# A change to a kernel

A Trainium2 kernel in raw Bass. Each change is traced through the code before it is run; then its result is given, and at the end why.

## The inputs

From the reference program:

~~~python
kernel_name = 'mk_macaron_d1_jaxref_r4_2db4b9'
_drawn_inputs = setup_inputs
def setup_inputs(seed: int=0):
    np.random.seed(seed)
    _w = jnp.asarray
    def _L0_attn_setup():
        import jax, jax.numpy as jnp
        import numpy as np
        import math
        DIM = 256
        ATTN_DIM = 256
        B, S = (2, 1024)
        key = jax.random.key(seed)
        k1, k2, k3 = jax.random.split(key, 3)
        x = jax.random.normal(k1, (B, S, DIM), dtype=jnp.float32)
        W_qkv = jax.random.normal(k2, (3 * ATTN_DIM, DIM), dtype=jnp.float32) * (1.0 / math.sqrt(DIM))
        b_qkv = jax.random.normal(k3, (3 * ATTN_DIM,), dtype=jnp.float32) * 0.01
        return {'x': x, 'W_qkv': W_qkv, 'b_qkv': b_qkv}
    _L0_attn_in = _L0_attn_setup()
    def _L0_ffn_setup():
        import jax, jax.numpy as jnp
        import numpy as np
        D_MODEL = 256
        D_FF = 512
        NUM_EXPERTS = 16
        TOP_K = 2
        CAPACITY_FACTOR = 1.25
        BATCH, SEQ = (4, 512)
        key = jax.random.key(seed)
        k0, k1, k2, k3 = jax.random.split(key, 4)
        x = jax.random.normal(k0, (BATCH, SEQ, D_MODEL), jnp.float32)
        gate_w = jax.random.normal(k1, (NUM_EXPERTS, D_MODEL), jnp.float32) / np.float32(np.sqrt(D_MODEL))
        w1 = jax.random.normal(k2, (NUM_EXPERTS, D_MODEL, D_FF), jnp.float32) / np.float32(np.sqrt(D_MODEL))
        w2 = jax.random.normal(k3, (NUM_EXPERTS, D_FF, D_MODEL), jnp.float32) / np.float32(np.sqrt(D_FF))
        return {'x': x, 'gate_w': gate_w, 'w1': w1, 'w2': w2}
    _L0_ffn_in = _L0_ffn_setup()
    _d = {'L0_attn_x': _L0_attn_in['x'], 'L0_attn_W_qkv': _L0_attn_in['W_qkv'], 'L0_attn_b_qkv': _L0_attn_in['b_qkv'], 'L0_ffn_gate_w': _L0_ffn_in['gate_w'], 'L0_ffn_w1': _L0_ffn_in['w1'], 'L0_ffn_w2': _L0_ffn_in['w2']}
    _x0 = _d['L0_attn_x']
    _d['L0_attn_x'] = jax.random.normal(jax.random.fold_in(jax.random.key(seed), 1), (8, 1024, 256), dtype=_x0.dtype)
    del _x0
    return _d
def setup_inputs(seed=0):
    import zlib
    import numpy as np
    out = dict(_drawn_inputs(seed))
    spreads = {}
    factors = {}
    for name, (base, spread) in spreads.items():
        noise = np.random.default_rng([zlib.crc32(name.encode()), seed]).standard_normal(out[name].shape)
        drawn = base * np.exp(spread * noise) if base else spread * noise
        out[name] = jnp.asarray(drawn.astype(out[name].dtype))
    for name, factor in factors.items():
        out[name] = (out[name] * factor).astype(out[name].dtype)
    return out
~~~

## The kernel

This version passes the check below. Parts that the changes do not touch are left out, as marked.

~~~python
from contextlib import ExitStack
import numpy as np
import concourse.bass as bass
from concourse import mybir
F32 = mybir.dt.float32
F32R = mybir.dt.float32r
BF16 = mybir.dt.bfloat16
F16 = mybir.dt.float16
I32 = mybir.dt.int32
U32 = mybir.dt.uint32
ALU = mybir.AluOpType
ACT = mybir.ActivationFunctionType
AX = mybir.AxisListType
P = 128
BATCH, SEQ, D = 8, 1024, 256
T = BATCH * SEQ
E, FF, TOPK = 16, 512, 2
CAP = int(1.25 * T * TOPK / E)
DC = D // P
FC = FF // P
TPC = SEQ // P
HALF = TPC // 2
CHUNKS = T // SEQ
TPE = CAP // P
NST = E * TPE
GRP = 2
GPE = TPE // GRP
# ... lines 28 to 34 stand in the diff
BANK = 512
NSLOT = E * CAP
PICKS = TOPK * TPC
NXG = 10
WIDE = 4
NYO = 5
AHEAD = 7
NYB = 8
assert CAP % P == 0 and TPE % GRP == 0 and PAIR % NXG == 0 and PAIR % NYO == 0
def after(eng, sem, n):
    if not (isinstance(n, int) and n <= 0):
        eng.wait_ge(sem, n)
def stand_alone(eng, s):
    eng.sem_inc(s.stood_alone, 1)
def in_turn(eng, first, last, body):
    body(first)
    with eng.Fori(first + 1, last) as i:
        body(i)
    body(last)
# ... lines 54 to 57 left out
def setup_constants(nc, ctx, s, gate_wT):
    def sb(name, shape, dt):
        return ctx.enter_context(nc.sbuf_tensor(name, shape, dt))
    s.ident = sb("ident", [P, P], F32)
# ... lines 62 to 65 left out
    s.iota_tile = sb("iota_tile", [P, NST], F16)
# ... lines 67 to 72 stand in the diff
    s.minus_half = sb("minus_half", [P, TPC], F32)
# ... lines 74 to 76 left out
    s.chosen_by = sb("chosen_by", [P, E], I32)
    s.gather_idx = sb("gather_idx", [P, NST], U32)
    s.scatter_idx = sb("scatter_idx", [P, NST], U32)
    s.pick_slot = sb("pick_slot", [P, CHUNKS * PICKS], U32)
# ... lines 81 to 83 left out
    s.preloaded = ctx.enter_context(nc.semaphore("preloaded"))
    s.psum = ctx.enter_context(nc.psum_tensor("psum", [P, 8 * BANK], F32))
    tmp = ExitStack()
# ... lines 87 to 92 stand in the diff
    s.constants_ok = ctx.enter_context(nc.semaphore("constants_ok"))
    with nc.Block() as block:
# ... lines 95 to 98 left out
        def _(pool):
# ... lines 100 to 105 stand in the diff
                (s.ident_bf, 1.0, ALU.not_equal, -1, 1),
# ... lines 107 to 112 left out
        def _(dve):
            dve.memset(s.ident[:], 0.0).then_inc(filled, 1)
# ... lines 115 to 118 left out
            dve.memset(s.minus_half[:], -0.5)
# ... lines 120 to 126 stand in the diff
            dve.memset(s.chunk_at[:], 0.0)
            dve.tensor_copy(s.spare[:], spare_i[:]).then_inc(s.constants_ok, 1)
# ... lines 129 to 131 left out
def norm_factors(pool, s, mv, vareps, rstd, shift, sem, c):
# ... lines 133 to 142 left out
class Router:
    CHOSEN = 7
    def __init__(self, nc, ctx, s, name, source, rows, banks, last_banks=None, picks=False):
        def sb(n, shape, dt):
            return ctx.enter_context(nc.sbuf_tensor(f"{name}_{n}", shape, dt))
        def sem(n):
            return s.sems.enter_context(nc.semaphore(f"{name}_{n}"))
        self.nc, self.s, self.source, self.banks, self.last_banks = nc, s, source, banks, last_banks
# ... lines 151 to 157 stand in the diff
        self.vareps = sb("vareps", [P, TPC], F32)
        self.rstd = sb("rstd", [P, TPC], F32)
        self.shift = sb("shift", [P, TPC], F32)
# ... lines 161 to 165 left out
        self.idf = sb("idf", [P, TOPK, TPC], F32)
# ... lines 167 to 169 left out
        self.wt = sb("wt", [P, TOPK, TPC], F32)
# ... lines 171 to 177 stand in the diff
        self.rank_i = sb("rank_i", [P, TOPK, TPC], I32)
        self.high = sb("high", [P, TOPK, TPC], I32)
        self.low = sb("low", [P, TOPK, TPC], I32)
        self.lowf = sb("lowf", [P, TOPK, TPC], F32)
        self.over = sb("over", [P, TOPK, TPC], F32)
# ... lines 183 to 197 stand in the diff
        self.chosen_ok = sem("chosen_ok")
# ... lines 199 to 213 stand in the diff
        banks = self.banks_of(c)
        b = banks[u % len(banks)]
        return self.s.psum[:, b * BANK:(b + 1) * BANK]
    def wait_bank(self, pe, u, c):
        banks = self.banks_of(c)
        if banks is self.last_banks:
            return
# ... lines 221 to 227 stand in the diff
        after(sp, self.normed, (c - 1) * TPC + (h + 1) * HALF)
        sp.dma_start(self.xc[:, h * HALF:(h + 1) * HALF, :], self.half(self.source, c, h)).then_inc(self.x_in[h], 16)
# ... lines 230 to 240 stand in the diff
                dve.wait_ge(self.x_in[j // HALF], c * 16 + 16)
            last = dve.bn_stats(self.stats[:, j, :], self.xc[:, j, :])
# ... lines 243 to 252 left out
    def pool_scale(self, pool, c):
        pool.wait_ge(self.meanvar, c + 1)
        norm_factors(pool, self.s, self.mv, self.vareps, self.rstd, self.shift, self.scaled, c)
    def act_norm(self, act, c, tiles=range(TPC)):
# ... lines 257 to 265 stand in the diff
            pe.wait_ge(self.normed, c * TPC + 2 * u + 2)
            self.wait_bank(pe, u, c)
# ... lines 268 to 274 stand in the diff
            after(act, self.logits, c)
        for u in units:
            act.wait_ge(self.turned, c * 4 + u + 1)
            act.activation(self.xnT[:, :, 2 * u * P:(2 * u + 2) * P],
                           self.bank(u, c).rearrange("p (d t) -> p d t", d=DC), ACT.Copy).then_inc(self.read[u], 1)
# ... lines 280 to 314 left out
        def link(ins):
            self.links += 1
            ins.then_inc(self.chain, 1)
            dve.wait_ge(self.chain, c * self.CHAIN + self.links)
        return link
    def dve_largest(self, dve, c):
        self.links = 0
        link = self.dve_link(dve, c)
# ... lines 323 to 330 left out
    def dve_choose(self, dve, c):
        link = self.dve_link(dve, c)
# ... lines 333 to 339 left out
        link(dve.reciprocal(self.rsum[:], self.sum2[:]))
        if self.picks:
# ... lines 342 to 348 stand in the diff
            self.oh[:].rearrange("p k j e -> p (k j) e"),
            s.iota_e[:].unsqueeze(1).to_broadcast([P, TOPK * TPC, E]),
            self.idf[:].rearrange("p k j -> p (k j)").unsqueeze(2).to_broadcast([P, TOPK * TPC, E]), ALU.is_equal))
        dve.tensor_tensor(self.chosen[:], self.oh[:, 0], self.oh[:, 1], ALU.add).then_inc(self.chosen_ok, 1)
        assert self.links == self.CHOSEN
    def pool_gates(self, pool, c):
        pool.wait_ge(self.chain, c * self.CHAIN + self.CHOSEN)
        pool.tensor_tensor(
            self.gt[:].rearrange("p k j e -> p (k j) e"), self.oh[:].rearrange("p k j e -> p (k j) e"),
# ... lines 358 to 366 stand in the diff
        after(pe, self.carried, c)
        self.wait_bank(pe, 5, c)
        n = TPC * E
        bank = self.bank(5, c)
# ... lines 371 to 377 left out
    def dve_place(self, dve, c):
        link = self.dve_link(dve, c)
# ... lines 380 to 382 left out
        for k in range(TOPK):
            last = dve.tensor_tensor(self.rk[:, k], self.oh[:, k], counts, ALU.mult)
        last.then_inc(self.read[5], 1)
        dve.wait_ge(self.read[5], c + 1)
        with self.nc.allow_low_precision("counts up to TPC per partition, exact in bfloat16"):
            dve.tensor_reduce(self.taken[:], self.chosen[:].rearrange("p j e -> p e j"), AX.X, ALU.add)
        link(dve.tensor_reduce(self.rank[:].rearrange("p k j -> p (k j)"),
# ... lines 390 to 406 stand in the diff
        if 0 in tiles:
            after(dve, self.listed, c)
        for j in tiles:
            dve.tensor_scalar(self.onehot_row[:, j, 0, :], s.iota_tile[:, 0:P], self.lowf[:, 0, j:j + 1],
                              None, ALU.is_equal)
            for k in range(TOPK):
                dve.tensor_scalar(self.onehot_tile[:, j, k, :], s.iota_tile[:], self.tilef[:, k, j:j + 1],
                                  s.token[:, j:j + 1], ALU.is_equal, ALU.mult).then_inc(self.onehots, 1)
    def pool_onehots(self, pool, c):
        pool.wait_ge(self.chain, c * self.CHAIN + self.CHAIN)
        after(pool, self.listed, c)
        stand_alone(pool, self.s)
        for j in range(TPC):
            pool.tensor_scalar(self.onehot_row[:, j, 1, :], self.s.iota_tile[:, 0:P],
                               self.lowf[:, 1, j:j + 1], None, ALU.is_equal).then_inc(self.row_onehots, 1)
    def pe_list(self, pe, c):
        self.wait_bank(pe, 6, c)
        n = TPC * TOPK
        for i in range(n):
            j, k = i // TOPK, i % TOPK
            pe.wait_ge(self.onehots, c * n + i + 1)
            if k == 1:
                pe.wait_ge(self.row_onehots, c * TPC + j + 1)
            last = pe.matmul(self.bank(6, c)[:, 0:NST], self.onehot_row[:, j, k, :], self.onehot_tile[:, j, k, :],
                             start=(i == 0), stop=(i == n - 1))
        last.then_inc(self.listed, 1)
# ... lines 433 to 436 left out
    def dve_list(self, dve, c):
        s = self.s
        dve.wait_ge(self.listed, c + 1)
        found = self.bank(6, c)[:, 0:NST]
        dve.tensor_scalar(self.taken_slot[:], found, 1.0, s.chunk_at[:, 0:1], ALU.min, ALU.mult)
        dve.tensor_tensor(s.slots[:], found, s.slots[:], ALU.add).then_inc(self.read[6], 1)
        dve.wait_ge(self.read[6], c + 1)
# ... lines 444 to 449 stand in the diff
        base = CHUNKS * self.CHAIN
        n = 0
        def link(ins):
            nonlocal n
# ... lines 454 to 461 stand in the diff
        link(dve.scalar_tensor_tensor(tok[:], s.slots[:], -1.0, emp[:], ALU.add, ALU.add))
        dve.tensor_copy(s.scatter_idx[:], tok[:])
        dve.memset(s.carry[:], 0.0)
        dve.memset(s.chunk_at[:], 0.0)
        link(dve.memset(s.slots[:], 0.0))
def route_phase(nc, s, name, source):
    with ExitStack() as ctx:
        r = Router(nc, ctx, s, name, source, s.rows1, banks=list(range(7)), picks=True)
        scratch = [ctx.enter_context(nc.sbuf_tensor(f"{name}_fin{i}", [P, NST], F32)) for i in range(3)]
        spare_zeroed = ctx.enter_context(nc.semaphore(f"{name}_spare_zeroed"))
        end = CHUNKS - 1
# ... lines 473 to 483 left out
                def step(c):
                    if there(c, 2):
                        r.load(sp, c + 2, 0)
                        r.load(sp, c + 2, 1)
                    if there(c, 1):
                        r.store_rows(sp, c + 1)
# ... lines 490 to 508 left out
                def step(c):
                    if there(c, 2):
                        r.pool_scale(pool, c + 2)
                    r.pool_onehots(pool, c)
# ... lines 513 to 517 left out
                def step(c):
                    if there(c, 1):
                        r.act_turn(act, c + 1)
                        r.act_exp(act, c + 1)
                    if there(c, 2):
                        r.act_norm(act, c + 2)
# ... lines 524 to 529 left out
                def step(c):
                    r.dve_largest(dve, c)
                    if not (isinstance(c, int) and c == 0):
                        r.dve_list(dve, c - 1)
                    r.dve_choose(dve, c)
                    if there(c, 2):
                        r.dve_stats(dve, c + 2)
                    r.dve_place(dve, c)
                    r.dve_onehots(dve, c)
# ... lines 539 to 545 left out
                def step(c):
                    if there(c, 1):
                        r.pe_gate_start(pe, c + 1)
                    r.pe_rank(pe, c)
                    if there(c, 1):
                        r.pe_gate_end(pe, c + 1)
                    else:
                        r.pe_count(pe)
                    r.pe_list(pe, c)
# ... lines 555 to 558 left out
def expert_phase(nc, s, name, rows, stream=None):
    with ExitStack() as ctx:
        def sb(n, shape, dt):
            return ctx.enter_context(nc.sbuf_tensor(f"{name}_{n}", shape, dt))
        def sem(n):
            return s.sems.enter_context(nc.semaphore(f"{name}_{n}"))
# ... lines 565 to 571 left out
        xg = [sb(f"xg{i}", [P, GRP, width], F32) for i in range(NXG)]
# ... lines 573 to 575 left out
        hh = [sb(f"hh{i}", [P, FC, GT], F32R) for i in range(2)]
# ... lines 577 to 589 stand in the diff
# ... lines 590 to 595 left out
        scattered = [sem(f"scattered{i}") for i in range(NYO)]
# ... lines 597 to 600 left out
        end = NPAIR - 1
        def ahead(i, j, n, part):
            if j + n < PAIR:
                part(i, j + n)
            elif i is not end:
                part(i + 1, j + n - PAIR)
        with nc.Block() as block:
            @block.sync
            def _(sp):
                def load(e, p):
                    after(sp, w_split, e * 4 - 4)
                    w1 = s.w1[bass.ds(e * D, D), :].rearrange("(c p) f -> p c f", p=P)
# ... lines 613 to 641 stand in the diff
                    b = j % NXG
                    after(pool, weighted, (i * PAIR + j + 1 - NXG) * GRP)
                    stand_alone(pool, s)
                    for t in range(GRP):
                        k = (j % GPE) * GRP + t
                        pool.indirect_dma_start(
                            xg[b][:, t, :], None, rows[:, :],
                            bass.IndirectOffsetOnAxis(gidx[j // GPE][:, k:k + 1], axis=0),
                        ).then_inc(gathered[b], 16)
                def scatter(i, j):
                    b = j % NYO
# ... lines 653 to 662 stand in the diff
                    for q in gathered[w * GPE:(w + 1) * GPE]:
# ... lines 664 to 692 stand in the diff
            def _(pe):
# ... lines 694 to 704 left out
                def small(bank, sem):
                    pe.matmul(bank[:, 0:E], s.ones_bf[:], s.ident_bf[:, 0:E], start=True, stop=True).then_inc(sem, 1)
# ... lines 707 to 713 stand in the diff
                                k = d * GRP + t
                                last = pe.transpose(px[j % 2][:, k * P:(k + 1) * P],
# ... lines 716 to 722 stand in the diff
                def mm_up(i, j):
                    def some(tiles):
                        p, w, n_rows = j % 2, j // GPE, tiles * P
                        pe.wait_ge(x_lo, i * PAIR + j + 1)
# ... lines 727 to 775 left out
                chosen_by = [None, None]
# ... lines 777 to 781 left out
            def _(act):
# ... lines 783 to 787 left out
                def gelu(i, j):
                    p = j % 2
                    for q in range(2):
                        act.wait_ge(up, (i * PAIR + j) * 2 + q + 1)
# ... lines 792 to 795 left out
# ... lines 796 to 802 stand in the diff
                        return
                    after(act, scattered[y], (i * 2 + j // NYO) * 16 * GRP)
                    for t in range(GRP):
                        act.activation(yo[y][:, t, :], po[j % 2][:, t * D:(t + 1) * D], ACT.Copy,
                                       scale=xg[b][:, t, bass.ds(i * 2 + D + w, 1)]).then_inc(weighted, 1)
                def body(i):
# ... lines 809 to 859 left out
def attention_phase(nc, s, name):
    with ExitStack() as ctx:
        def sb(n, shape, dt):
            return ctx.enter_context(nc.sbuf_tensor(f"{name}_{n}", shape, dt))
        def sem(n):
            return s.sems.enter_context(nc.semaphore(f"{name}_{n}"))
# ... lines 866 to 873 left out
        shift = sb("shift", [P, TPC], F32)
# ... lines 875 to 890 left out
# ... lines 891 to 897 stand in the diff
# ... lines 898 to 904 left out
        normed = sem("normed")
# ... lines 906 to 924 left out
        bank = [psum[:, i * BANK:(i + 1) * BANK] for i in range(8)]
# ... lines 926 to 929 left out
        end = BATCH - 1
# ... lines 931 to 944 left out
        def bodies(eng, body):
            for b in range(BATCH):
# ... lines 947 to 954 stand in the diff
                def load_xa(b):
                    after(sp, normed, b * TPC)
                    for h in range(2):
                        after(sp, x1_out[h], b * 16)
                        sp.dma_start(xa[:, h * HALF:(h + 1) * HALF, :], r.half(s.x, b, h)).then_inc(xa_in[h], 16)
# ... lines 960 to 962 left out
                def load_xr(b, h):
                    after(sp, summed, (b - 1) * TPC + (h + 1) * HALF)
                    sp.wait_ge(x1_out[h], b * 16 + 16)
                    sp.dma_start(xr[:, h * HALF:(h + 1) * HALF, :], r.half(s.x1, b, h)).then_inc(xr_in[h], 16)
                def store_x2(b, h):
                    sp.wait_ge(summed, b * TPC + (h + 1) * HALF)
                    sp.dma_start(r.half(s.out, b, h), x2[:, h * HALF:(h + 1) * HALF, :]).then_inc(x2_out[h], 16)
                def body(b):
                    load_xr(b, 1)
# ... lines 972 to 986 stand in the diff
                with nc.allow_non_contiguous_dma("a bias per partition, once"):
# ... lines 988 to 995 left out
                for b in range(1, BATCH):
                    body(b)
# ... lines 998 to 1007 stand in the diff
                    pool.wait_ge(meanvar, b + 1)
                    norm_factors(pool, s, mv, vareps, rstd, shift, scaled, b)
                def bias(b, h):
                    pool.wait_ge(xr_in[h], b * 16 + 16)
                    rows = slice(h * HALF, (h + 1) * HALF)
# ... lines 1013 to 1024 left out
                def body(b):
# ... lines 1026 to 1033 left out
                    else:
# ... lines 1035 to 1041 stand in the diff
                gather_y(0, 1)
                gather_y(1, 0)
                scale(0)
                pool.wait_ge(w_in, 16 * 3)
# ... lines 1046 to 1052 stand in the diff
                    for u in units:
                        pe.wait_ge(normed, b * TPC + 2 * u + 2)
# ... lines 1055 to 1124 left out
                def body(b):
# ... lines 1126 to 1129 left out
                    for i in range(TPC):
                        turn_p(b, i)
                        if routed(b) and i == 5:
# ... lines 1133 to 1140 stand in the diff
                            r.pe_turn(pe, b - 1, [i - 1])
# ... lines 1142 to 1152 left out
                pe.wait_ge(w_ok, 3)
# ... lines 1154 to 1164 stand in the diff
                    if 0 in tiles:
                        act.wait_ge(scaled, b * NORM_STEPS + NORM_STEPS)
                        after(act, x_turned, b * XT)
                    for j in tiles:
                        act.activation(xan[:, j, :], xa[:, j, :], ACT.Identity, bias=shift[:, j:j + 1],
                                       scale=rstd[:, j:j + 1]).then_inc(normed, 1)
# ... lines 1171 to 1240 left out
            def _(dve):
                def combine(b, u):
                    pair = (2 * u, 2 * u + 1)
                    dve.wait_ge(xa_in[u * 2 // HALF], b * 16 + 16)
                    for k in range(TOPK):
                        first = b * PICKS + 4 * u + 2 * k
                        dve.wait_ge(y_in[first % NYB // 2], (first // NYB + 1) * 32)
                        for j in pair:
                            g, at = first + j % 2, b * PICKS + k * TPC + j
                            last = dve.scalar_tensor_tensor(xa[:, j, :], yb[g % NYB][:], s.pick_wt[:, at:at + 1],
# ... lines 1251 to 1319 left out
                def body(b):
                    for u in range(PROJ_V):
                        low_v(b, [u])
# ... lines 1323 to 1338 stand in the diff
                            norm_stats(b + 1, range((i - 3) * HALF, (i - 2) * HALF))
# ... lines 1340 to 1349 left out
                    if b is not end:
                        low_qk(b + 1, range(0, 4))
# ... lines 1352 to 1366 stand in the diff
                norm_mean_var(0)
                dve.wait_ge(w_in, 16 * 3)
                dve.tensor_scalar(bqk[:, 0:DC], bqk[:, 0:DC], SCALE, None, ALU.mult)
                dve.tensor_scalar(raw_w[:, :, 0:D], raw_w[:, :, 0:D], SCALE, None, ALU.mult).then_inc(w_ok, 1)
# ... lines 1371 to 1373 left out
                dve.tensor_tensor(wl[:], raw_w[:], wh[:].bitcast(F32), ALU.subtract).then_inc(w_ok, 1)
# ... lines 1375 to 1387 stand in the diff
    s.rows1, s.y1 = rows1, y1
# ... lines 1389 to 1395 left out
def kernel(L0_attn_x, L0_attn_W_qkv, L0_attn_b_qkv, L0_ffn_gate_w, L0_ffn_w1, L0_ffn_w2):
# ... lines 1397 to 1404 left out
        "w2": np.ascontiguousarray(L0_ffn_w2).reshape(E * FF, D),
# ... lines 1406 to 1412 stand in the diff
    out = nc.dram_tensor("out", (T + CAP, D), F32, kind="ExternalOutput").ap()
# ... lines 1414 to 1416 left out
~~~

## The check

Each version is built for the chip and then run in the instruction-level simulator with its race detector on. The run must end, and the outputs must be finite and agree with the reference within bounds. A version can fail by a data race, a semaphore race, a deadlock, NaN or inf, wrong values, a read of memory that it has not written, or a refusal by the build. The simulator fills memory that was never written with NaN and refuses most reads of bytes that still belong to an earlier tile.

## Change 1, to the kernel above

~~~diff
--- before.py
+++ after.py
@@ -28,7 +28,8 @@
 GT = GRP * P
 PAIR = 2 * GPE
 NPAIR = E // 2
-ROW = D + E
+ROW = 288
+TOKEN = D + E
 EPS = 1e-5
 SCALE = 1.0 / 16.0
 MASKED = -1e30
@@ -67,6 +68,7 @@
     s.gw_in = ctx.enter_context(nc.semaphore("const_gw_in"))
     s.iota_e = sb("iota_e", [P, E], F32)
     s.token = sb("token", [P, TPC], F32)
+    s.lost = sb("lost", [P, PICKS], F32)
     s.spare = sb("spare", [P, NST], F32)
     s.gw = sb("gw", [P, DC, E], F32)
     s.zeros = sb("zeros", [P, D], F32)
@@ -87,6 +89,7 @@
     iota_i = tmp.enter_context(nc.sbuf_tensor("iota_i", [P, NST], I32))
     spare_i = tmp.enter_context(nc.sbuf_tensor("spare_i", [P, NST], I32))
     token_i = tmp.enter_context(nc.sbuf_tensor("token_i", [P, TPC], I32))
+    lost_i = tmp.enter_context(nc.sbuf_tensor("lost_i", [P, PICKS], I32))
     filled = ctx.enter_context(nc.semaphore("const_filled"))
     iotas = ctx.enter_context(nc.semaphore("const_iotas"))
     s.stood_alone = ctx.enter_context(nc.semaphore("stood_alone"))
@@ -100,6 +103,7 @@
             pool.iota(iota_i[:], [[1, NST]], base=0, channel_multiplier=0).then_inc(iotas, 1)
             pool.iota(spare_i[:], [[0, E], [P, TPE]], base=T + 1, channel_multiplier=1).then_inc(iotas, 1)
             pool.iota(token_i[:], [[P, TPC]], base=1, channel_multiplier=1).then_inc(iotas, 1)
+            pool.iota(lost_i[:], [[P, PICKS]], base=NSLOT, channel_multiplier=1).then_inc(iotas, 1)
             pool.wait_ge(filled, 5)
             for m, fill, op, step, mult in (
                 (s.ident, 1.0, ALU.not_equal, -1, 1),
@@ -120,7 +124,8 @@
             dve.memset(s.zeros[:], 0.0)
             dve.memset(s.carry[:], 0.0)
             dve.memset(s.slots[:], 0.0)
-            dve.wait_ge(iotas, 3)
+            dve.wait_ge(iotas, 4)
+            dve.tensor_copy(s.lost[:], lost_i[:])
             dve.tensor_copy(s.iota_tile[:], iota_i[:])
             dve.tensor_copy(s.iota_e[:], iota_i[:, 0:E])
             dve.tensor_copy(s.token[:], token_i[:])
@@ -151,7 +156,10 @@
         self.rows, self.picks = rows, picks
         self.CHAIN = 13 if picks else 11
         self.xc = sb("xc", [P, TPC, D], F32)
-        self.xn = sb("xn", [P, TPC, D], F32)
+        if picks:
+            self.xn = [sb("xn", [P, TPC, D], F32)] * 2
+        else:
+            self.xn = [sb(f"xn{q}", [P, TPC, ROW], F32) for q in range(2)]
         self.xnT = sb("xnT", [P, DC, SEQ], F32)
         self.stats = sb("stats", [P, TPC, 6], F32)
         self.mv = sb("mv", [P, TPC, 2], F32)
@@ -171,7 +179,6 @@
         self.oh = sb("oh", [P, TOPK, TPC, E], F32)
         self.chosen = sb("chosen", [P, TPC, E], BF16)
         self.gt = sb("gt", [P, TOPK, TPC, E], F32)
-        self.gate = sb("gate", [P, TPC, E], F32)
         self.taken = sb("taken", [P, E], BF16)
         self.rk = sb("rk", [P, TOPK, TPC, E], F32)
         self.rank = sb("rank", [P, TOPK, TPC], F32)
@@ -183,15 +190,19 @@
         self.tile1 = sb("tile1", [P, TOPK, TPC], F32)
         self.tilef = sb("tilef", [P, TOPK, TPC], F32)
         self.at_slot = sb("at_slot", [P, TOPK, TPC], F32)
-        self.onehot_row = sb("onehot_row", [P, TPC, TOPK, P], F16)
-        self.onehot_tile = sb("onehot_tile", [P, TPC, TOPK, NST], F16)
-        self.taken_slot = sb("taken_slot", [P, NST], F32)
+        if picks:
+            self.onehot_row = sb("onehot_row", [P, TPC, TOPK, P], F16)
+            self.onehot_tile = sb("onehot_tile", [P, TPC, TOPK, NST], F16)
+            self.taken_slot = sb("taken_slot", [P, NST], F32)
+        else:
+            self.to_slot = sb("to_slot", [P, PICKS], U32)
         self.x_in = [sem(f"x_in{h}") for h in range(2)]
         self.stat = sem("stat")
         self.meanvar = sem("meanvar")
         self.scaled = sem("scaled")
         self.normed = sem("normed")
-        self.xn_out = sem("xn_out")
+        if picks:
+            self.xn_out = sem("xn_out")
         self.turned = sem("turned")
         self.logits = sem("logits")
         self.chain = sem("chain")
@@ -199,15 +210,18 @@
         if not picks:
             self.gate_parts = sem("gate_parts")
             self.gate_ok = sem("gate_ok")
-            self.gate_out = sem("gate_out")
+            self.sent = [sem(f"sent{q}") for q in range(2)]
         self.ranked = sem("ranked")
-        self.onehots = sem("onehots")
-        self.row_onehots = sem("row_onehots")
-        self.listed = sem("listed")
-        self.added = sem("added")
+        if picks:
+            self.onehots = sem("onehots")
+            self.row_onehots = sem("row_onehots")
+            self.listed = sem("listed")
+            self.added = sem("added")
         self.carried = sem("carried")
         self.counted = sem("counted")
         self.read = [sem(f"read{u}") for u in range(7)]
+    def xn_of(self, c):
+        return self.xn[0 if self.picks else c % 2]
     def banks_of(self, c):
         return self.last_banks if self.last_banks and isinstance(c, int) and c == CHUNKS - 1 else self.banks
     def bank(self, u, c):
@@ -221,7 +235,7 @@
         if len(banks) == 1 and u > 0:
             after(pe, self.read[u - 1], c + 1)
         else:
-            after(pe, self.read[u if len(banks) > 1 else 6], c)
+            after(pe, self.read[u if len(banks) > 1 else 5], c)
     def half(self, dram, c, h):
         return dram[bass.ds(c * SEQ + h * HALF * P, HALF * P), :].rearrange("(j p) d -> p j d", p=P)
     def load(self, sp, c, h):
@@ -230,11 +244,7 @@
     def store_rows(self, sp, c):
         sp.wait_ge(self.normed, c * TPC + TPC)
         dst = self.rows[bass.ds(c * SEQ, SEQ), 0:D]
-        sp.dma_start(dst.rearrange("(j p) d -> p j d", p=P), self.xn[:]).then_inc(self.xn_out, 16)
-    def store_gates(self, sp, c):
-        sp.wait_ge(self.gate_ok, c + 1)
-        dst = self.rows[bass.ds(c * SEQ, SEQ), D:ROW]
-        sp.dma_start(dst.rearrange("(j p) d -> p j d", p=P), self.gate[:]).then_inc(self.gate_out, 16)
+        sp.dma_start(dst.rearrange("(j p) d -> p j d", p=P), self.xn[0][:]).then_inc(self.xn_out, 16)
     def dve_stats(self, dve, c, tiles=range(TPC)):
         for j in tiles:
             if j % HALF == 0:
@@ -257,9 +267,12 @@
         if 0 in tiles:
             act.wait_ge(self.scaled, c * NORM_STEPS + NORM_STEPS)
             after(act, self.turned, c * 4)
-            after(act, self.xn_out, c * 16)
+            if self.picks:
+                after(act, self.xn_out, c * 16)
+            elif c > 1:
+                act.wait_ge(self.sent[c % 2], c // 2 * 16 * PICKS)
         for j in tiles:
-            act.activation(self.xn[:, j, :], self.xc[:, j, :], ACT.Identity, bias=self.shift[:, j:j + 1],
+            act.activation(self.xn_of(c)[:, j, 0:D], self.xc[:, j, :], ACT.Identity, bias=self.shift[:, j:j + 1],
                            scale=self.rstd[:, j:j + 1]).then_inc(self.normed, 1)
     def pe_turn(self, pe, c, units=range(4)):
         for u in units:
@@ -268,7 +281,7 @@
             bank = self.bank(u, c)
             for k in range(4):
                 d, j = k // 2, 2 * u + k % 2
-                last = pe.transpose(bank[:, k * P:(k + 1) * P], self.xn[:, j, d * P:(d + 1) * P], self.s.ident[:])
+                last = pe.transpose(bank[:, k * P:(k + 1) * P], self.xn_of(c)[:, j, d * P:(d + 1) * P], self.s.ident[:])
             last.then_inc(self.turned, 1)
     def act_turn(self, act, c, units=range(4)):
         if 0 in units:
@@ -342,7 +355,7 @@
             wt = s.pick_wt[:, bass.ds(c * PICKS, PICKS)].rearrange("p (k j) -> p k j", k=TOPK)
         else:
             wt = self.wt[:]
-            after(dve, self.gate_ok, c)
+            after(dve, self.gate_parts, c)
         dve.scalar_tensor_tensor(wt, self.top[:, :, 0:TOPK].rearrange("p j k -> p k j"), 0.5,
                                  self.rsum[:].unsqueeze(1).to_broadcast([P, TOPK, TPC]), ALU.mult, ALU.mult)
         link(dve.tensor_tensor(
@@ -358,9 +371,20 @@
             self.wt[:].rearrange("p k j -> p (k j)").unsqueeze(2).to_broadcast([P, TOPK * TPC, E]),
             ALU.mult).then_inc(self.gate_parts, 1)
         pool.wait_ge(self.gate_parts, c + 1)
-        after(pool, self.gate_out, c * 16)
         stand_alone(pool, self.s)
-        pool.tensor_tensor(self.gate[:], self.gt[:, 0], self.gt[:, 1], ALU.add).then_inc(self.gate_ok, 1)
+        pool.tensor_tensor(self.xn_of(c)[:, :, D:TOKEN], self.gt[:, 0], self.gt[:, 1], ALU.add)
+        pool.tensor_scalar(self.xn_of(c)[:, :, TOKEN:TOKEN + 1].bitcast(U32), self.s.token[:].unsqueeze(2),
+                           float(c * SEQ - 1), None, ALU.add).then_inc(self.gate_ok, 1)
+    def pool_send(self, pool, c):
+        pool.wait_ge(self.gate_ok, c + 1)
+        pool.wait_ge(self.chain, c * self.CHAIN + self.CHAIN)
+        pool.wait_ge(self.normed, (c + 1) * TPC)
+        for g in range(PICKS):
+            k, j = g // TPC, g % TPC
+            pool.indirect_dma_start(
+                self.rows[:, :], bass.IndirectOffsetOnAxis(self.to_slot[:, g:g + 1], axis=0),
+                self.xn_of(c)[:, j, :], None,
+            ).then_inc(self.sent[c % 2], 16)
     def pe_rank(self, pe, c):
         s = self.s
         pe.wait_ge(self.chosen_ok, c + 1)
@@ -390,17 +414,24 @@
                                self.rk[:].rearrange("p k j e -> p (k j) e"), AX.X, ALU.add))
         dve.tensor_tensor(s.carry[:], s.carry[:], self.taken[:], ALU.add).then_inc(self.carried, 1)
         dve.tensor_scalar(self.over[:], self.rank[:], float(CAP), 1000.0, ALU.is_ge, ALU.mult)
+        if not self.picks:
+            link(dve.scalar_tensor_tensor(self.at_slot[:], self.idf[:], float(CAP), self.rank[:], ALU.mult, ALU.add))
+            link(dve.scalar_tensor_tensor(self.at_slot[:], self.over[:], 1000.0, self.at_slot[:], ALU.mult, ALU.add))
+            for q in range(2):
+                after(dve, self.sent[q], (c + 1 - q) // 2 * 16 * PICKS)
+            link(dve.tensor_tensor(self.to_slot[:], self.at_slot[:].rearrange("p k j -> p (k j)"), s.lost[:], ALU.min))
+            assert self.links == self.CHAIN
+            return
         link(dve.tensor_copy(self.rank_i[:], self.rank[:]))
         dve.tensor_scalar(self.high[:], self.rank_i[:], 7, None, ALU.arith_shift_right)
         dve.scalar_tensor_tensor(self.tile1[:], self.idf[:], float(TPE), self.over[:], ALU.mult, ALU.add)
         link(dve.tensor_scalar(self.low[:], self.rank_i[:], P - 1, None, ALU.bitwise_and))
         dve.tensor_copy(self.lowf[:], self.low[:])
         link(dve.tensor_tensor(self.tilef[:], self.high[:], self.tile1[:], ALU.add))
-        if self.picks:
-            link(dve.scalar_tensor_tensor(self.at_slot[:], self.idf[:], float(CAP), self.rank[:], ALU.mult, ALU.add))
-            link(dve.scalar_tensor_tensor(self.at_slot[:], self.over[:], 1000.0, self.at_slot[:], ALU.mult, ALU.add))
-            dve.tensor_scalar(s.pick_slot[:, bass.ds(c * PICKS, PICKS)].rearrange("p (k j) -> p k j", k=TOPK),
-                              self.at_slot[:], float(NSLOT), None, ALU.min)
+        link(dve.scalar_tensor_tensor(self.at_slot[:], self.idf[:], float(CAP), self.rank[:], ALU.mult, ALU.add))
+        link(dve.scalar_tensor_tensor(self.at_slot[:], self.over[:], 1000.0, self.at_slot[:], ALU.mult, ALU.add))
+        dve.tensor_scalar(s.pick_slot[:, bass.ds(c * PICKS, PICKS)].rearrange("p (k j) -> p k j", k=TOPK),
+                          self.at_slot[:], float(NSLOT), None, ALU.min)
         assert self.links == self.CHAIN
     def dve_onehots(self, dve, c, tiles=range(TPC)):
         s = self.s
@@ -444,6 +475,9 @@
         dve.tensor_scalar(s.chunk_at[:], s.chunk_at[:], float(SEQ), None, ALU.add)
         dve.tensor_tensor(s.slots[:], s.slots[:], self.taken_slot[:], ALU.add).then_inc(self.added, 1)
         dve.wait_ge(self.added, c + 1)
+    def dve_counted(self, dve):
+        dve.wait_ge(self.counted, 1)
+        dve.tensor_copy(self.s.chosen_by[:], self.bank(5, CHUNKS - 1)[:, BANK - E:BANK])
     def dve_finish(self, dve, scratch):
         s = self.s
         tok, gat, emp = scratch
@@ -454,8 +488,7 @@
             n += 1
             ins.then_inc(self.chain, 1)
             dve.wait_ge(self.chain, base + n)
-        dve.wait_ge(self.counted, 1)
-        dve.tensor_copy(s.chosen_by[:], self.bank(5, CHUNKS - 1)[:, BANK - E:BANK])
+        self.dve_counted(dve)
         dve.tensor_scalar(gat[:], s.slots[:], -1.0, 0.0, ALU.add, ALU.max)
         link(dve.scalar_tensor_tensor(emp[:], s.slots[:], 0.0, s.spare[:], ALU.is_equal, ALU.mult))
         dve.tensor_copy(s.gather_idx[:], gat[:])
@@ -577,13 +610,18 @@
         hl = [sb(f"hl{i}", [P, FC, GT], F32R) for i in range(2)]
         yo = [sb(f"yo{i}", [P, GRP, D], F32) for i in range(NYO)]
         half = GPE * GRP
-        gidx = [sb(f"gidx{i}", [P, half], U32) for i in range(2)]
-        sidx = [sb(f"sidx{i}", [P, half], U32) for i in range(2)]
+        per_group = 16 * GRP if stream is None else 16
+        first = stream is None
+        if first:
+            gidx = [sb(f"gidx{i}", [P, half], U32) for i in range(2)]
+            empty = sb("empty", [P, TPE, ROW], F32)
         w_in = [sem(f"w_in{i}") for i in range(2)]
         w_split = sem("w_split")
         gathered = [sem(f"gathered{i}") for i in range(NXG)]
-        gidx_ok = sem("gidx_ok")
-        sidx_ok = sem("sidx_ok") if stream is not None else None
+        if first:
+            gidx_ok = sem("gidx_ok")
+            blank = sem("blank")
+            emptied = sem("emptied")
         turned = sem("turned")
         x_hi = sem("x_hi")
         x_lo = sem("x_lo")
@@ -613,29 +651,44 @@
                     w2 = s.w2[bass.ds(e * FF, FF), :].rearrange("(c p) d -> p c d", p=P)
                     sp.dma_start(raw1[p][:], w1).then_inc(w_in[p], 16)
                     sp.dma_start(raw2[p][:], w2).then_inc(w_in[p], 16)
-                def step(i):
-                    load(i * 2, 0)
-                    load(i * 2 + 1, 1)
+                def take(i, j):
+                    after(sp, scattered[j % NYO], (i * 2 + j // NYO + 1 - NXG // NYO) * 16 * GRP)
+                    sp.dma_start(xg[j % NXG][:], rows[bass.ds((i * PAIR + j) * GT, GT), :].rearrange(
+                        "(t p) d -> p t d", p=P)).then_inc(gathered[j % NXG], 16)
+                def clear(e):
+                    sp.dma_start(s.rows[bass.ds(e * CAP, CAP), :].rearrange("(t p) d -> p t d", p=P),
+                                 empty[:]).then_inc(emptied, 16)
                 def store(i, j):
                     sp.wait_ge(weighted, (i * PAIR + j + 1) * GRP)
                     sp.dma_start(s.y1[bass.ds((i * PAIR + j) * GT, GT), :].rearrange("(t p) d -> p t d", p=P),
                                  yo[j % NYO][:]).then_inc(scattered[j % NYO], 16)
                 def body(i):
                     for j in range(PAIR):
-                        store(i, j)
+                        if first:
+                            store(i, j)
+                        else:
+                            ahead(i, j, AHEAD, take)
+                        if j % GPE == 2 and first:
+                            clear(i * 2 + j // GPE)
                         if j == 0 and i is not end:
                             load(i * 2 + 2, 0)
                         if j == GPE and i is not end:
                             load(i * 2 + 3, 1)
-                sp.wait_ge(gathered[1], 16 * GRP)
-                load(1, 1)
-                if stream is None:
+                if first:
+                    sp.wait_ge(gathered[1], 16 * GRP)
+                    load(1, 1)
+                    sp.wait_ge(blank, 1)
                     in_turn(sp, 0, end, body)
                     for q in scattered:
                         sp.wait_ge(q, 16 * NPAIR * PAIR // NYO)
+                    sp.wait_ge(emptied, 16 * E)
                 else:
-                    with sp.Fori(1, NPAIR) as i:
-                        step(i)
+                    for j in range(2):
+                        take(0, j)
+                    load(1, 1)
+                    for j in range(2, AHEAD):
+                        take(0, j)
+                    in_turn(sp, 0, end, body)
             @block.gpsimd
             def _(pool):
                 def gather(i, j):
@@ -653,10 +706,9 @@
                     pool.wait_ge(weighted, (i * PAIR + j + 1) * GRP)
                     stand_alone(pool, s)
                     for t in range(GRP):
-                        k = (j % GPE) * GRP + t
                         pool.indirect_dma_start(
                             stream[:, :],
-                            bass.IndirectOffsetOnAxis(sidx[j // GPE][:, k:k + 1], axis=0),
+                            bass.IndirectOffsetOnAxis(xg[j % NXG][:, t, TOKEN:TOKEN + 1].bitcast(U32), axis=0),
                             yo[b][:, t, :], None, compute_op=ALU.add,
                         ).then_inc(scattered[b], 16)
                 def gather_columns(i, w):
@@ -664,29 +716,33 @@
                         after(pool, q, i * 16 * GRP)
                     pool.tensor_copy(gidx[w][:], s.gather_idx[:, bass.ds((i * 2 + w) * half, half)]).then_inc(gidx_ok, 1)
                     pool.wait_ge(gidx_ok, i * 2 + w + 1)
-                def scatter_columns(i, w):
+                def scatters_landed(i, w):
                     for q in scattered:
                         after(pool, q, (i * 2 + w) * 16 * GRP)
-                    pool.tensor_copy(sidx[w][:], s.scatter_idx[:, bass.ds((i * 2 + w) * half, half)]).then_inc(sidx_ok, 1)
-                    pool.wait_ge(sidx_ok, i * 2 + w + 1)
                 def body(i):
                     for j in range(PAIR):
+                        if not first:
+                            if j % GPE == 0:
+                                scatters_landed(i, j // GPE)
+                            scatter(i, j)
+                            continue
                         if (j + AHEAD) % PAIR == GPE and (i is not end or j + AHEAD < PAIR):
                             gather_columns(i + (j + AHEAD) // PAIR, 1)
                         if (j + AHEAD) % PAIR == 0 and i is not end:
                             gather_columns(i + 1, 0)
                         ahead(i, j, AHEAD, gather)
-                        if stream is not None:
-                            if j % GPE == 0:
-                                scatter_columns(i, j // GPE)
-                            scatter(i, j)
-                gather_columns(0, 0)
-                for j in range(AHEAD):
-                    if j == GPE:
-                        gather_columns(0, 1)
-                    gather(0, j)
+                if first:
+                    gather_columns(0, 0)
+                    for j in range(AHEAD):
+                        if j == GPE:
+                            gather_columns(0, 1)
+                        gather(0, j)
+                    pool.memset(empty[:, :, 0:TOKEN], 0.0)
+                    pool.memset(empty[:, :, TOKEN + 1:ROW], 0.0)
+                    pool.tensor_scalar(empty[:, :, TOKEN:TOKEN + 1].bitcast(U32), s.spare[:, 0:TPE].unsqueeze(2), -1.0,
+                                       None, ALU.add).then_inc(blank, 1)
                 in_turn(pool, 0, end, body)
-                if stream is not None:
+                if not first:
                     for q in scattered:
                         pool.wait_ge(q, E * 16 * GRP)
             @block.tensor
@@ -707,7 +763,7 @@
                 def turn(i, j):
                     def some(tiles):
                         b = j % NXG
-                        pe.wait_ge(gathered[b], (i + 1) * 16 * GRP)
+                        pe.wait_ge(gathered[b], (i + 1) * per_group)
                         after(pe, x_lo, i * PAIR + j - 1)
                         for d in range(DC):
                             for t in range(tiles):
@@ -716,7 +772,7 @@
                                                     xg[b][:, t, d * P:(d + 1) * P], s.ident[:])
                         last.then_inc(turned, 1)
                     def none():
-                        pe.wait_ge(gathered[j % NXG], (i + 1) * 16 * GRP)
+                        pe.wait_ge(gathered[j % NXG], (i + 1) * per_group)
                         pe.wait_ge(x_lo, i * PAIR + j - 1)
                         small(px[j % 2], turned)
                     where_taken(j, some, none)
@@ -796,7 +852,7 @@
                 def weight(i, j):
                     b, y, w = j % NXG, j % NYO, j // GPE
                     act.wait_ge(down, i * PAIR + j + 1)
-                    if stream is None:
+                    if first:
                         after(act, scattered[y], (i * 2 + j // NYO) * 16)
                         act.activation(yo[y][:].rearrange("p t d -> p (t d)"), po[j % 2],
                                        ACT.Copy).then_inc(weighted, GRP)
@@ -891,7 +947,6 @@
         xr = sb("xr", [P, TPC, D], F32)
         x2 = r.xc
         raw_w = sb("raw_w", [P, DC, 3 * D], F32)
-        scratch = [sb(f"fin{i}", [P, NST], F32) for i in range(3)]
         w_in = sem("w_in")
         w_ok = sem("w_ok")
         xa_in = [sem(f"xa_in{h}") for h in range(2)]
@@ -947,8 +1002,6 @@
                 body(b)
         def routed(b):
             return b > 0
-        def listed_in(b):
-            return b > 1
         with nc.Block() as block:
             @block.sync
             def _(sp):
@@ -972,15 +1025,11 @@
                     if b < end:
                         store_x1(b + 1, 0)
                         store_x1(b + 1, 1)
-                    if routed(b):
-                        r.store_rows(sp, b - 1)
                     store_x2(b, 0)
                     if b < end:
                         load_xr(b + 1, 0)
                     if b < end - 1:
                         load_xa(b + 2)
-                    if routed(b):
-                        r.store_gates(sp, b - 1)
                     store_x2(b, 1)
                 load_xa(0)
                 sp.dma_start(raw_w[:], s.wqkvT.rearrange("(c p) e -> p c e", p=P)).then_inc(w_in, 16)
@@ -998,10 +1047,6 @@
                 sp.wait_ge(s.preloaded, 16 * 4)
                 for q in x2_out:
                     sp.wait_ge(q, BATCH * 16)
-                r.store_rows(sp, end)
-                r.store_gates(sp, end)
-                sp.wait_ge(r.xn_out, 16 * CHUNKS)
-                sp.wait_ge(r.gate_out, 16 * CHUNKS)
             @block.gpsimd
             def _(pool):
                 def scale(b):
@@ -1035,7 +1080,7 @@
                         r.pool_scale(pool, b)
                     if routed(b):
                         r.pool_gates(pool, b - 1)
-                        r.pool_onehots(pool, b - 1)
+                        r.pool_send(pool, b - 1)
                     if b < end - 1:
                         gather_y(b + 2, 0)
                 gather_y(0, 0)
@@ -1046,7 +1091,9 @@
                 bias(0, 0)
                 bodies(pool, body)
                 r.pool_gates(pool, end)
-                r.pool_onehots(pool, end)
+                r.pool_send(pool, end)
+                for q in range(2):
+                    pool.wait_ge(r.sent[q], CHUNKS // 2 * 16 * PICKS)
             @block.tensor
             def _(pe):
                 def turn_x(b, units=range(XT)):
@@ -1133,8 +1180,6 @@
                             r.pe_logits(pe, b - 1)
                         if i + 2 < TPC:
                             scores(b, i + 2)
-                        if listed_in(b) and i == 0:
-                            r.pe_list(pe, b - 2)
                         if i > 0:
                             mix(b, i - 1)
                         if routed(b) and 1 <= i < 5:
@@ -1154,11 +1199,9 @@
                 qk(0)
                 bodies(pe, body)
                 r.pe_gate_start(pe, end)
-                r.pe_list(pe, end - 1)
                 r.pe_gate_end(pe, end)
                 r.pe_rank(pe, end)
                 r.pe_count(pe)
-                r.pe_list(pe, end)
             @block.scalar
             def _(act):
                 def norm(b, tiles):
@@ -1323,16 +1366,12 @@
                         if u == 1:
                             maximum(b, 0)
                             maximum(b, 1)
-                        if listed_in(b) and u < 3:
-                            r.dve_onehots(dve, b - 2, range(2 + 2 * u, 4 + 2 * u))
                     for i in range(TPC):
                         low_p(b, i)
                         if routed(b) and i == 5:
                             r.dve_largest(dve, b - 1)
                         if i + 2 < TPC:
                             maximum(b, i + 2)
-                        if listed_in(b) and i == 0:
-                            r.dve_list(dve, b - 2)
                         if i > 0:
                             residual(b, i - 1)
                         if i in (3, 4) and b < end:
@@ -1352,15 +1391,12 @@
                         if routed(b):
                             r.dve_place(dve, b - 1)
                         low_qk(b + 1, range(4, PROJ_QK))
-                        if routed(b):
-                            r.dve_onehots(dve, b - 1, range(0, 2))
                     route_stats(b, TPC - 2)
                     residual(b, TPC - 1)
                     route_stats(b, TPC - 1)
                     if b is end:
                         r.dve_choose(dve, b - 1)
                         r.dve_place(dve, b - 1)
-                        r.dve_onehots(dve, b - 1)
                 for u in range(TPC // 2):
                     combine(0, u)
                     norm_stats(0, (2 * u, 2 * u + 1))
@@ -1375,13 +1411,10 @@
                 low_x(0)
                 low_qk(0)
                 bodies(dve, body)
-                r.dve_list(dve, end - 1)
                 r.dve_largest(dve, end)
                 r.dve_choose(dve, end)
                 r.dve_place(dve, end)
-                r.dve_onehots(dve, end)
-                r.dve_list(dve, end)
-                r.dve_finish(dve, scratch)
+                r.dve_counted(dve)
 def macaron(nc, x, wqkvT, bqkv, gate_wT, w1, w2, rows1, rows, y1, x1, out):
     s = Shared()
     s.x, s.wqkvT, s.bqkv, s.w1, s.w2, s.rows, s.x1, s.out = x, wqkvT, bqkv, w1, w2, rows, x1, out
@@ -1406,7 +1439,7 @@
     }
     nc = bacc.Bacc("TRN2", target_bir_lowering=False, num_devices=1)
     aps = {n: nc.dram_tensor(n, a.shape, F32, kind="ExternalInput").ap() for n, a in arrays.items()}
-    rows = nc.dram_tensor("rows", (T, ROW), F32, kind="Internal").ap()
+    rows = nc.dram_tensor("rows", (NSLOT + PICKS * P, ROW), F32, kind="Internal").ap()
     rows1 = nc.dram_tensor("rows1", (T, D), F32, kind="Internal").ap()
     y1 = nc.dram_tensor("y1", (NSLOT + P, D), F32, kind="Internal").ap()
     x1 = nc.dram_tensor("x1", (T, D), F32, kind="Internal").ap()
~~~

### Trace

1. The hunks in order.
- ROW goes from 272 to 288, and TOKEN=272 is new.
- Constants: `s.lost` and `lost_i`, a fourth iota, and the wait on `iotas` 3→4.
- Router buffers: two `xn` of [P,8,288] for the attention router; `gate` removed; one-hots and `taken_slot` kept only for `picks`; `to_slot` new.
- Router semaphores: `sent[0..1]` replaces `gate_out`; `xn_out`, `onehots`, `row_onehots`, `listed` and `added` kept only for `picks`.
- `wait_bank` unit 0 waits on `read[5]` instead of `read[6]`.
- `store_gates` removed; `act_norm`, `pe_turn` and the `dve_choose` wait retargeted.
- `pool_gates` writes gates and token into `xn`; `pool_send` scatters it.
- `dve_place` has a new branch; `dve_counted` is split out.
- Expert phase: `per_group`, `empty`, `blank`, `emptied`, `take`, `clear`; `sidx` removed, with scatter offsets read from `xg`.
- Attention phase: list work and row stores removed, sends added. DRAM `rows` grows to 22528×288.

2. Constants. T=8192, CAP=1280, NSLOT=20480, PICKS=16. `lost` is 20480+128g+p, maximum 22527, the last row of `rows`. Pool issues four iotas with one increment each and DVE waits for 4. The copy into `s.lost` precedes the DVE copy that raises `constants_ok`. Closed.

3. Does the link count still equal CHAIN=11? Choosing gives 7. Placing gives `rank` 8, the first `at_slot` 9, the second 10, `to_slot` 11. The assert holds. `over` is written before link 9, whose wait precedes its reader. An overfull pick gets 1000·1000 plus a small number, above any `lost`, so `min` sends it to its own spare row. A kept pick stays below 20480. All integers are exact in fp32. `(k j)` order gives g=k*8+j, the order `pool_send` decodes.

4. Is `to_slot` overwritten under a running scatter? The waits are `(c + 1 - q) // 2 * 16 * PICKS`. c=0: 0 and 0. c=1: 256 and 0. c=4: 512 and 512. c=7: 1024 and 768. Those are exactly the even and odd chunks below c. Chunk c's own sends need chain value (c+1)*11, which comes later, so no other increment can meet the wait.

5. Is `xn[q]` reused safely? `act_norm` waits `sent[c % 2]` for `c // 2 * 256`: c=2 gives 256, c=3 gives 256, c=7 gives 768, each covering chunk c-2. `turned` still covers PE's readers. Pool's gate write waits on c's seventh link, which follows logits, transposes and that norm, hence the same sends. DVE's placing of c-1 has also waited on them. The gate and token columns are disjoint from 0:D, so they may be written beside PE reads.

6. `pool_gates` raises `gate_ok` only on the token op, after the gate add. Does it cover the add? The Trainium skill calls the GpSimd queue strict FIFO per core, and each core serves its own 16 partitions in both ops. The gap it warns of concerns another core's partitions. The add and the token op touch disjoint columns. `pool_send` waits for `gate_ok`, the full chain and `normed` at (c+1)*8.

7. Does `gate_parts` suffice for `wt` and `oh`? Both are read by the op that increments it. `gt` is rewritten by Pool only after `pool_send` has waited for `gate_ok`. Closed.

8. Cycle check. In body b Pool does gates(b-1) and then send(b-1), waiting for DVE's place(b-1) in body b. That place waits only for sends up to b-2, issued in Pool body b-1. The removed `pool_onehots(b-1)` waited for the same chain value, so later `gather_y` calls are no worse off. At the end, Pool waits 4*256=1024 on each `sent`, matching four chunks of 16 scatters.

9. PSUM: with one bank, unit 0 of c waits for `read[5]`≥c. That increment comes from DVE's reads of the rank bank, now the final unit of chunk c-1. `pe_rank(end)` waits for `chosen_ok`, after place(end-1) on DVE. `dve_counted` waits for `counted`. What `pe_count` waits for is left out and unchanged.

10. `clear` runs at j=2 and 7, giving e=2i and 2i+1, 16 DMAs; SP waits `blank` first and `emptied` 256 at the end. `empty` columns 0:272, 272 and 273:288 are all written. Its token is T+1+p+128t minus 1, at most 9471, inside `out`'s 9472 rows. The expert block ends before the attention sends.

11. `take`: group n=10i+j covers rows 256n, and the last is 79 → row 20479. Reuse of `xg[b]` needs group n-10's scatter. The wait is `(i*2 + j//5 - 1)*32`: n=10 gives 32 (group 0), n=15 gives 64 (group 5), n=79 gives 15*32=480 (group 69). Group 5's scatter on the same semaphore starts only after `weight` saw 32, so the count is unambiguous. That scatter follows `weighted`, hence the transposes and the scale read. PE waits `(i+1)*16`, one DMA per buffer and pair.

12. Could SP stall the experts? At j=0 it takes group 10i+7, needing group 10i-3, then loads expert 2i+2. At j=5 it takes 10i+12, needing 10i+2, then loads 2i+3 once the split of 2i+1 is counted. Neither needs an unissued take. The last pair takes only for j=0,1,2.

13. Scatter offsets come from `xg` column 272, bitcast to U32. The token op writes s.token+c*1024-1, converted to an integer; every DMA moves the bits. Tokens are unique within one expert, and empty slots name distinct spare rows. `scatters_landed` waits (2i+w)*32 on all five semaphores before the next expert. Expert order in DRAM matches the slots.

14. Space: the attention router adds 10240 bytes per partition for `xn`, while one-hots 9216, `taken_slot` 640, `gate` 512 and `fin` 1920 go. The first expert phase gains 11520, with `xg` at 20480 when rows are 256 wide, hi/lo hidden buffers 16384 and `yo` 10240. The total cannot be formed, but growth is small.

15. Who writes `xn` columns 273:288 before `pool_send` reads `self.xn_of(c)[:, j, :]`? ACT writes 0:256, Pool 256:272 and 272. Nothing printed writes the 15 padding columns, though `empty` clears its own. The scatter reads them. The SBUF region is reused after the routing and expert phases released theirs, where large buffers such as `xc`, `xnT` and weights were fully written, so the physical bytes probably hold finite leftovers. Downstream nothing computes on them: PE reads 0:256, ACT reads a gate column, and the offset reads 272. The addresses are not printed, so an unwritten-memory finding remains possible rather than certain.

16. Forecast: ordering, counts, indices and capacity hold. The riskiest new access is the padding read of step 15. No compute operand takes those columns, and earlier phases plausibly filled the bytes. A pass is more likely than not, with a never-written read as the chief alternative.

Verdict before the run: it passes the check (chance of passing: 62 in 100).

### Result

The version read memory that it had not written, or went out of bounds.

~~~text
RuntimeError: Attempt to read data for sbuf tensor at_route_xn0 (id: 110) accessed memory that's potentially conflicting with
  - m1_w1h0 (line 595, 
~~~

## Trying a fix

Step 15 names it: `pool_send` reads `at_route_xn0` columns 273:288, which nothing fills. Line 595 belongs to `m1_w1h0`, likely an earlier expert-phase tile on those bytes; the message is cut there. Both `xn` buffers need padding written before their first send.

~~~diff
--- before.py
+++ after.py
@@ -1087,4 +1087,6 @@
                 gather_y(0, 1)
                 gather_y(1, 0)
+                for q in range(2):
+                    pool.memset(r.xn[q][:, :, TOKEN + 1:ROW], 0.0)
                 scale(0)
                 pool.wait_ge(w_in, 16 * 3)
~~~

The two memsets give columns 273:288 of both buffers an owner. They precede the gate and token ops on Pool, so the `gate_ok` wait in `pool_send` covers them, as `blank` covers the memsets of `empty`. ACT writes other columns, and no count or space total changes. The remaining risk is a later fault in sends, row loads or offset scatters that the stop at the first send hid; a pass is likely. Chance of passing: 82 in 100.

The patched version passed the check.

The run confirms that filling the padding of both `xn` buffers is enough for the check; the patched version was not run on a chip. The patch cures the fault, with no wait added and no part of the change given up. No other printed buffer needs the same repair. By the diff's line offsets, line 595 of the changed version is line 562 of the kernel above, the `return` of `sb` in `expert_phase`, so `m1_w1h0` is a tile of an expert phase; which of its calls carries the prefix `m1` rests on left-out lines.

## Why change 1 failed

The deciding rule is in the stated check: it refuses most reads of bytes that still belong to an earlier tile, and a DMA reads every column of its source, used or not. Before the change each DMA source was as wide as its fields: `xn` had D columns, all written by `act_norm`, and the gates left from `self.gate`, which Pool wrote whole.

On a chip the old bytes would only travel into padding of `rows` and back into `xg`. The printed consumers use columns below 256 for the transposes, a gate column up to 14+256+1=271 for the scale, and 272 for the offset. None uses the padding, so by the code only the checker objects. No chip run shows it.

The trace in hindsight. Step 15 found the place and then closed it wrongly. After noting that the scatter reads the unwritten columns, it argued that "the physical bytes probably hold finite leftovers". Leftovers of another tile are exactly what the stated check refuses, and a read of bytes never written is on its list of failures too, so by the stated check the unprinted addresses did not decide between a pass and a failure. The harmless downstream use answers a question about values, not about the read. The printed code was enough: three write ranges against one full-row DMA source on every chunk, beside the new `pool.memset(empty[:, :, TOKEN + 1:ROW], 0.0)`, which covers the same columns in the sister buffer. Step 15 therefore ranked a certain failure as "possible rather than certain", and step 16 forecast a pass.

Step 14's listed byte counts recount correctly, but it leaves out `s.lost` and `to_slot` (64 bytes each) and the growth of a ROW-wide `xg`, 10·2·16·4=1280 bytes. Neither bears on this result. Step 11 miscounts one wait: for n=79, i=7 and j=9 give (14+1+1-2)*32=448, not "15*32=480". Group 69 is the 14th group on its semaphore, so 448 is the count that covers it, and the conclusion of the step stands.

To carry over. When a row is padded wider than its fields and a DMA moves the whole row, add up the written column ranges against the DMA's source range. A gap fails this check even if nothing computes on it, whether the bytes are unwritten or an earlier tile's.
